# Per-buffer completion semaphores for the B/C row stores in the setup phase of a Mamba cross-attention and BitLinear FFN kernel

A Trainium2 kernel in raw Bass, reviewed for correctness before it was run.

## The reference

~~~python
import numpy as np
import jax
import jax.numpy as jnp
def _softmax(x, axis=-1):
    return jax.nn.softmax(x, axis=axis)
def _gelu(x):
    return jax.nn.gelu(x, approximate=True)
def _silu(x):
    return jax.nn.silu(x)
def _sigmoid(x):
    return jax.nn.sigmoid(x)
def _layernorm(x, axis=-1, eps=1e-05):
    m = jnp.mean(x, axis=axis, keepdims=True)
    v = jnp.var(x, axis=axis, keepdims=True)
    return (x - m) / jnp.sqrt(v + eps)
def _scatter_add(tgt, idx, src, axis=0):
    return tgt.at[idx].add(src)
def _segment_sum(src, seg, n):
    return jax.ops.segment_sum(src, seg, n)
kernel_name = 'mk_flamingo_gated_d1_seqx_r4_42acc5'
def setup_inputs(seed: int=0):
    np.random.seed(seed)
    _w = jnp.asarray
    def _rec_inputs():
        import jax
        import jax.numpy as jnp
        _rk = jax.random.key(seed)
        x = 2.818e-05 + 1 * jax.random.normal(jax.random.fold_in(_rk, 1), (4, 512, 512), jnp.float32)
        _lenS = 512 - jax.random.randint(jax.random.fold_in(_rk, 7), (4,), 0, max(1, 512 // 4) + 1, jnp.int32)
        _lenS2 = 512 - jax.random.randint(jax.random.fold_in(_rk, 8), (4,), 0, max(1, 512 // 4) + 1, jnp.int32)
        _ctx_1024P = jax.random.normal(jax.random.fold_in(_rk, 11), (4, 16, 256), jnp.float32)
        _ctx_1024c = jax.random.dirichlet(jax.random.fold_in(_rk, 511), 0.3 * jnp.ones((16,), jnp.float32), (4, 512))
        _ctx_1024t = jnp.einsum('bsk,bkd->bsd', _ctx_1024c, _ctx_1024P)
        _ctx_1024t = _ctx_1024t * jax.lax.rsqrt(jnp.mean(jnp.square(_ctx_1024t)) + 1e-12) * 0.953939
        ctx_1024 = 7.22013e-05 + 1.00017 * (_ctx_1024t + 0.3 * jax.random.normal(jax.random.fold_in(_rk, 611), (4, 512, 256), jnp.float32))
        _g = jax.random.normal(jax.random.fold_in(_rk, 9001), (2, 1), jnp.float32)
        _g = jnp.sign(_g) * jnp.maximum(jnp.abs(_g), 1.0) + (_g == 0) * 1.0
        g_xattn = _g[0]
        g_ffn = _g[1]
        return (x, ctx_1024, g_xattn, g_ffn)
    x, ctx_1024, g_xattn, g_ffn = _rec_inputs()
    def _L0_xattn_setup():
        import jax, jax.numpy as jnp
        import numpy as np
        B_, L_, D_MODEL = (4, 512, 256)
        D_STATE, D_CONV, EXPAND = (16, 4, 2)
        D_INNER = EXPAND * D_MODEL
        DT_RANK = (D_MODEL + 15) // 16
        def silu(x):
            return x * jax.nn.sigmoid(x)
        key = jax.random.key(seed)
        ks = jax.random.split(key, 10)
        f32 = jnp.float32
        hidden_states = jax.random.normal(ks[0], (B_, L_, D_MODEL), dtype=f32)
        z = jax.random.normal(ks[1], (B_, D_INNER, L_), dtype=f32)
        in_proj_w = jax.random.normal(ks[2], (D_INNER, D_MODEL), dtype=f32) * 0.02
        conv_w = jax.random.normal(ks[3], (D_INNER, 1, D_CONV), dtype=f32) * 0.1
        conv_b = jax.random.normal(ks[4], (D_INNER,), dtype=f32) * 0.02
        x_proj_w = jax.random.normal(ks[5], (DT_RANK + 2 * D_STATE, D_INNER), dtype=f32) * 0.02
        dt_proj_w = jax.random.uniform(ks[6], (D_INNER, DT_RANK), dtype=f32, minval=-DT_RANK ** (-0.5), maxval=DT_RANK ** (-0.5))
        dt = jnp.exp(jax.random.uniform(ks[7], (D_INNER,), dtype=f32, minval=np.log(0.001), maxval=np.log(0.1)))
        dt_proj_b = jnp.log(jnp.expm1(dt))
        A_log = jnp.log(jnp.broadcast_to(jnp.arange(1, D_STATE + 1, dtype=f32), (D_INNER, D_STATE)))
        D = jnp.ones((D_INNER,), f32)
        return {'hidden_states': hidden_states, 'z': z, 'in_proj_w': in_proj_w, 'conv_w': conv_w, 'conv_b': conv_b, 'x_proj_w': x_proj_w, 'dt_proj_w': dt_proj_w, 'dt_proj_b': dt_proj_b, 'A_log': A_log, 'D': D}
    _L0_xattn_all = _L0_xattn_setup()
    _L0_xattn_in = {k: v for k, v in _L0_xattn_all.items() if k in ('in_proj_w', 'conv_w', 'conv_b', 'x_proj_w', 'dt_proj_w', 'dt_proj_b', 'A_log', 'D')}
    del _L0_xattn_all
    def _L0_ffn_setup():
        import jax, jax.numpy as jnp
        import numpy as np
        EPS = 1e-05
        RMS_EPS = 1e-06
        def _rmsnorm(x):
            return x * jax.lax.rsqrt(jnp.mean(x * x, axis=-1, keepdims=True) + RMS_EPS)
        def _act_quant(x):
            scale = 127.0 / jnp.clip(jnp.max(jnp.abs(x), axis=-1, keepdims=True), EPS)
            q = jnp.round(jnp.clip(x * scale, -128.0, 127.0)) / scale
            return x + jax.lax.stop_gradient(q - x)
        def _weight_quant(w):
            scale = 1.0 / jnp.clip(jnp.mean(jnp.abs(w)), EPS)
            q = jnp.round(jnp.clip(w * scale, -1.0, 1.0)) / scale
            return w + jax.lax.stop_gradient(q - w)
        def _bitlinear(x, w):
            xq = _act_quant(_rmsnorm(x))
            wq = _weight_quant(w)
            return jnp.einsum('bsi,oi->bso', xq, wq)
        key = jax.random.key(seed)
        k1, k2, k3, k4 = jax.random.split(key, 4)
        B, S, D, F = (2, 512, 512, 2048)
        x = jax.random.normal(k1, (B, S, D), dtype=jnp.float32)
        w_gate = jax.random.normal(k2, (F, D), dtype=jnp.float32) * 0.02
        w_up = jax.random.normal(k3, (F, D), dtype=jnp.float32) * 0.02
        w_down = jax.random.normal(k4, (D, F), dtype=jnp.float32) * 0.02
        return {'x': x, 'w_gate': w_gate, 'w_up': w_up, 'w_down': w_down}
    _L0_ffn_all = _L0_ffn_setup()
    _L0_ffn_in = {k: v for k, v in _L0_ffn_all.items() if k in ('w_gate', 'w_up', 'w_down')}
    del _L0_ffn_all
    return {'x': x, 'ctx_1024': ctx_1024, 'g_xattn': g_xattn, 'g_ffn': g_ffn, 'L0_xattn_in_proj_w': _L0_xattn_in['in_proj_w'], 'L0_xattn_conv_w': _L0_xattn_in['conv_w'], 'L0_xattn_conv_b': _L0_xattn_in['conv_b'], 'L0_xattn_x_proj_w': _L0_xattn_in['x_proj_w'], 'L0_xattn_dt_proj_w': _L0_xattn_in['dt_proj_w'], 'L0_xattn_dt_proj_b': _L0_xattn_in['dt_proj_b'], 'L0_xattn_A_log': _L0_xattn_in['A_log'], 'L0_xattn_D': _L0_xattn_in['D'], 'L0_ffn_w_gate': _L0_ffn_in['w_gate'], 'L0_ffn_w_up': _L0_ffn_in['w_up'], 'L0_ffn_w_down': _L0_ffn_in['w_down']}
def reference(x, ctx_1024, g_xattn, g_ffn, L0_xattn_in_proj_w, L0_xattn_conv_w, L0_xattn_conv_b, L0_xattn_x_proj_w, L0_xattn_dt_proj_w, L0_xattn_dt_proj_b, L0_xattn_A_log, L0_xattn_D, L0_ffn_w_gate, L0_ffn_w_up, L0_ffn_w_down):
    import jax
    import jax.numpy as jnp
    def _L0_xattn_ref(hidden_states, z, in_proj_w, conv_w, conv_b, x_proj_w, dt_proj_w, dt_proj_b, A_log, D):
        import jax, jax.numpy as jnp
        import numpy as np
        B_, L_, D_MODEL = (4, 512, 256)
        D_STATE, D_CONV, EXPAND = (16, 4, 2)
        D_INNER = EXPAND * D_MODEL
        DT_RANK = (D_MODEL + 15) // 16
        def silu(x):
            return x * jax.nn.sigmoid(x)
        Bsz, L, _ = hidden_states.shape
        d_inner, _, d_conv = conv_w.shape
        dt_rank = dt_proj_w.shape[1]
        d_state = A_log.shape[1]
        x = jnp.einsum('bld,ed->bel', hidden_states, in_proj_w)
        xc = jax.lax.conv_general_dilated(x, conv_w, window_strides=(1,), padding=[(d_conv - 1, 0)], feature_group_count=d_inner, dimension_numbers=('NCH', 'OIH', 'NCH'))
        x = silu(xc + conv_b[None, :, None])
        x_dbl = jnp.einsum('bdl,ed->bel', x, x_proj_w)
        dt_low, Bm, Cm = jnp.split(x_dbl, [dt_rank, dt_rank + d_state], axis=1)
        dt = jnp.einsum('brl,dr->bdl', dt_low, dt_proj_w)
        dt = jax.nn.softplus(dt + dt_proj_b[None, :, None])
        A = -jnp.exp(A_log)
        dt_t = jnp.moveaxis(dt, -1, 0)
        B_t = jnp.moveaxis(Bm, -1, 0)
        C_t = jnp.moveaxis(Cm, -1, 0)
        u_t = jnp.moveaxis(x, -1, 0)
        def step(state, inp):
            d, b, c, u = inp
            dA = jnp.exp(d[..., None] * A)
            state = state * dA + (d * u)[..., None] * b[:, None, :]
            y = jnp.einsum('bdn,bn->bd', state, c)
            return (state, y)
        state0 = jnp.zeros((Bsz, d_inner, d_state), x.dtype)
        _, ys = jax.lax.scan(step, state0, (dt_t, B_t, C_t, u_t))
        y = jnp.moveaxis(ys, 0, 2)
        y = y + D[None, :, None] * x
        y = y * silu(z)
        return jnp.swapaxes(y, 1, 2)
    def _L0_ffn_ref(x, w_gate, w_up, w_down):
        import jax, jax.numpy as jnp
        import numpy as np
        EPS = 1e-05
        RMS_EPS = 1e-06
        def _rmsnorm(x):
            return x * jax.lax.rsqrt(jnp.mean(x * x, axis=-1, keepdims=True) + RMS_EPS)
        def _act_quant(x):
            scale = 127.0 / jnp.clip(jnp.max(jnp.abs(x), axis=-1, keepdims=True), EPS)
            q = jnp.round(jnp.clip(x * scale, -128.0, 127.0)) / scale
            return x + jax.lax.stop_gradient(q - x)
        def _weight_quant(w):
            scale = 1.0 / jnp.clip(jnp.mean(jnp.abs(w)), EPS)
            q = jnp.round(jnp.clip(w * scale, -1.0, 1.0)) / scale
            return w + jax.lax.stop_gradient(q - w)
        def _bitlinear(x, w):
            xq = _act_quant(_rmsnorm(x))
            wq = _weight_quant(w)
            return jnp.einsum('bsi,oi->bso', xq, wq)
        gate = jax.nn.silu(_bitlinear(x, w_gate))
        up = _bitlinear(x, w_up)
        return _bitlinear(gate * up, w_down)
    x = x + jnp.tanh(g_xattn[0]) * _L0_xattn_ref(ctx_1024, _layernorm(x, axis=-1), L0_xattn_in_proj_w, L0_xattn_conv_w, L0_xattn_conv_b, L0_xattn_x_proj_w, L0_xattn_dt_proj_w, L0_xattn_dt_proj_b, L0_xattn_A_log, L0_xattn_D)
    x = x + jnp.tanh(g_ffn[0]) * _L0_ffn_ref(_layernorm(x, axis=-1), L0_ffn_w_gate, L0_ffn_w_up, L0_ffn_w_down)
    return x
_drawn_inputs = setup_inputs
def setup_inputs(seed=0):
    import zlib
    import numpy as np
    out = dict(_drawn_inputs(seed))
    spreads = {'L0_xattn_D': (1.0, 0.6)}
    factors = {'L0_xattn_conv_b': 4.047,
     'L0_xattn_x_proj_w': 8.0,
     'L0_xattn_dt_proj_w': 8.0,
     'L0_xattn_dt_proj_b': 8.0,
     'L0_xattn_A_log': 8.0}
    for name, (base, spread) in spreads.items():
        noise = np.random.default_rng([zlib.crc32(name.encode()), seed]).standard_normal(out[name].shape)
        drawn = base * np.exp(spread * noise) if base else spread * noise
        out[name] = jnp.asarray(drawn.astype(out[name].dtype))
    for name, factor in factors.items():
        out[name] = (out[name] * factor).astype(out[name].dtype)
    return out
~~~

## The kernel before

This version failed with a semaphore race:

~~~text
SemaphoreRace: Activation (I-5423) waits for semaphore $108 c_bst >= 16, which can be met by SP (I-74) (incremented it to 16) and also by SP (I-78) (incremented it to 32): on hardware the wait may pass after either.
~~~

Parts that the change does not touch are left out, as marked.

~~~python
from contextlib import ExitStack
import concourse.bass as bass
from concourse import mybir
F32 = mybir.dt.float32
BF16 = mybir.dt.bfloat16
FP8 = mybir.dt.float8e4
ALU = mybir.AluOpType
ACT = mybir.ActivationFunctionType
AX = mybir.AxisListType.X
P = 128
BATCH, L, D = 4, 512, 512
DC = 256
NS = 16
RANK = 16
TAPS = 4
F = 2048
NT = D // P
UNITS = BATCH * NT
KC = DC // P
NPROJ = 64
BROW = 32
GW = 256
FC = F // GW
FK = F // P
WCH = 2048
NW = D * F // P // WCH
LN_EPS, RMS_EPS, Q_EPS = 1e-5, 1e-6, 1e-5
MAGIC = 1.5 * 2.0 ** 23
CH = 2
NCH = NS // CH
POOLED = (1, 3)
OWN = [n for n in range(NS) if n // CH not in POOLED]
NO = len(OWN)
NP = len(POOLED)
NDB = 4
NH = 3
DK = 3
DPARTS = -(-FK // DK)
HR = FK // 4
NB = 4
VE, RR, NMR, M2, XS, R2, SS, RH, M3, REC2, FAC, MH = range(12)
CS, EC, OSC = (14, 15), (16, 17), (18, 19)
ROOT_F = F ** 0.5
SEMAPHORES = """c_a c_small c_ctx0 c_ctx1 c_ctx2 c_ctx3 c_x c_w c_bst c_ust c_g0 c_g1 c_g2
    k_const k_acc k_lag2 k_tap k_conv k_u k_px k_xp k_rows k_tr k_xdT k_v k_dt k_st k_zs k_a
    k_abs k_abv k_ws k_wm k_p1 k_p3
    d_xz0 d_xz1 d_xr0 d_xr1 d_bbc0 d_bbc1 d_bbc2 d_bbc3 d_c0 d_c1 d_u0 d_u1 d_out0 d_out1
    s_ccur s_exp s_dbu s_scan s_mul s_pmul s_pytr s_cb s_ytr s_du s_skip s_skd s_zn s_zt s_sz s_szp s_szT s_y s_x1
    f_bn f_rr f_nm f_xn f_xs f_e f_xm f_xqp f_xqT f_gu f_t f_up f_a f_h f_sq f_mh f_rh f_hs f_hm
    f_hqp f_hqT f_dn f_o""".split()
def past(eng, sem, value):
    if value > 0:
        eng.wait_ge(sem, value)
def carve(area, at, cols, dt=F32):
    v = area[:, at:at + cols]
    return v if dt == F32 else v.bitcast(dt)
def build(nc, x, ctxT, g_x, g_f, w_in, w_conv, b_conv, w_xp, w_dt, b_dt, a_log, d_skip, w_gate, w_up, w_down,
          bc_rows, u_rows, out):
    with ExitStack() as stack:
        def sb(name, shape, dt=F32):
            return stack.enter_context(nc.sbuf_tensor(name, shape, dt))
        def ps(name, shape, dt=F32):
            return stack.enter_context(nc.psum_tensor(name, shape, dt))
        dt_all = sb("dt_all", [P, UNITS, L])
        x1 = dt_all[:, :, :].rearrange("p s (t c) -> p s t c", t=NT)
        u_all = sb("u_all", [P, UNITS, L])
        u_in = [u_all[:, i, :] for i in range(2)]
        c_bc = [u_all[:, 2 + CH * j:2 + CH * j + CH, :] for j in range(NP)]
        hp = [u_all[:, 2 + CH * (NP + j):2 + CH * (NP + j) + CH, :] for j in range(NP)]
        t_buf = [u_all[:, 10 + i // 2, GW * (i % 2):GW * (i % 2) + GW] for i in range(NB)]
        up_buf = [u_all[:, 12 + i // 2, GW * (i % 2):GW * (i % 2) + GW] for i in range(NB)]
        one_row = sb("one_row", [P, 1])
        wq_gu = sb("wq_gu", [P, NT, FC, 2, GW], FP8)
        wq_dn = sb("wq_dn", [P, FK, D], FP8)
        ident = sb("ident", [P, P])
        ones = sb("ones", [P, P])
        neg_half = sb("neg_half", [P, UNITS])
        neg_magic = sb("neg_magic", [P, 1])
        a_raw = sb("a_raw", [P, NT, NS])
        a_neg = sb("a_neg", [P, NT, NS])
        d_raw = sb("d_raw", [P, NT])
        g_raw = sb("g_raw", [P, 2])
        tgate = sb("tgate", [P, 2])
        w_sum = sb("w_sum", [P, 3 * NW])
        w_mean = sb("w_mean", [P, 3])
        w_inv = sb("w_inv", [P, 3])
        k_gate = sb("k_gate", [P, 1])
        k_prod = sb("k_prod", [P, 1])
        k_out = sb("k_out", [P, 1])
        z_mv = sb("z_mv", [P, UNITS, 2])
        z_rstd = sb("z_rstd", [P, UNITS])
        z_nmr = sb("z_nmr", [P, UNITS])
        xdT = sb("xdT", [P, BATCH, NT, 2 * NS])
        c_cur = sb("c_cur", [P, NT, NS])
        zn = sb("zn", [P, L])
        zt = sb("zt", [P, L])
        szT = sb("szT", [P, NT * P])
        st_x = sb("st_x", [P, UNITS, 6])
        w_xp_sb = sb("w_xp_sb", [P, NT, NPROJ])
        w_cv = sb("w_cv", [P, NT, TAPS])
        b_cv = sb("b_cv", [P, NT])
        b_bc = sb("b_bc", [P, NS, L])
        area_f = sb("area_f", [P, NW * WCH])
        area_s = sb("area_s", [P, 10752])
        h_main = carve(area_f, 0, F)
        hqT = [carve(area_f, 2048 + 1024 * i, F // 2, BF16).rearrange("p (k t) -> p k t", t=P) for i in range(2)]
        xn = carve(area_f, 4608, D)
        xqT = [carve(area_f, 5120 + 256 * i, D // 2, BF16).rearrange("p (k t) -> p k t", t=P) for i in range(2)]
        o_buf = [carve(area_f, 5632 + D * i, D) for i in range(2)]
        st6 = carve(area_f, 6656, 6)
        mv = carve(area_f, 6664, 2)
        sm = carve(area_f, 6672, 32)
        sq_out = carve(area_f, 6704, F // 2, BF16)
        h_late = carve(area_s, 0, F)
        db = [carve(area_s, 1024 * i, 1024).rearrange("p (n l) -> p n l", n=CH) for i in range(NDB)]
        h_st = [carve(area_s, 4096 + L * i, L) for i in range(NH)]
        p_st = [carve(area_s, 5632 + L * i, L) for i in range(NH)]
        du = [carve(area_s, 7168 + L * i, L) for i in range(2)]
        du_skip = carve(area_s, 8192, L)
        xz = [carve(area_s, 8704 + L * i, L) for i in range(2)]
        xr = [carve(area_s, 9728 + L * i, L) for i in range(2)]
        stage = [b_bc[:, :, :].rearrange("p n l -> p (n l)"), area_f[:, :], area_f[:, :]]
        ctx_sb = carve(area_s, 0, 4096).rearrange("p (b k l) -> p b k l", b=BATCH, k=KC)
        xc = [carve(area_s, 4096 + L * i, L) for i in range(4)] + [zn[:, :]]
        w_in_sb = carve(area_s, 6144, 1024).rearrange("p (k e) -> p k e", k=KC)
        xb = [carve(area_s, 8704 + L * i, L) for i in range(4)] + [carve(area_s, 7168, L)]
        w_dt_sb = carve(area_s, 8192, L)
        rows = [zt[:, :], szT[:, :]]
        pA = ps("pA", [P, 2, 512])
        pC = ps("pC", [P, 2, 512])
        pY = ps("pY", [P, 512])
        pG = [ps("pG0", [P, 512]), ps("pG1", [P, 512])]
        pT = ps("pT", [P, 512])
        px = [pA[:, 0, :], pA[:, 1, :], pC[:, 0, :], pC[:, 1, :]]
        pv = [pG[i % 2][:, :] for i in range(2 * NT)] + px + [pG[0][:, :], pG[1][:, :], px[0], px[1]]
        p_late = px
        p_mean = (pY[:, 2 * P:], pG[1][:, :], pG[0][:, :])
        S = {n: stack.enter_context(nc.semaphore(n)) for n in SEMAPHORES}
        block = stack.enter_context(nc.Block())
        def ternary(m, c):
            return wq_gu[:, c, :, m, :] if m < 2 else wq_dn[:, NT * c:NT * c + NT, :]
        def as_ternary(m, v):
            return v.rearrange("p (c f) -> p c f", f=GW if m < 2 else D)
        def raw(m, c):
            return stage[m][:, c * WCH:(c + 1) * WCH]
        abs_out = wq_dn[:, 0:2 * NT, :].rearrange("p k d -> p (k d)").bitcast(BF16)
        def gate_bank(c):
            return pG[(c + 1) % 2]
        def h_of(t):
            return h_main if t < UNITS - NT or t % 2 else h_late
        def tile_x1(t):
            return x1[:, (t // NT) * NT:(t // NT) * NT + NT, t % NT, :]
        def col(i):
            return sm[:, i:i + 1]
        @block.sync
        def _(sp):
            def store_bc(b):
                sp.wait_ge(S["k_rows"], b + 1)
                sp.dma_start(bc_rows[b], rows[b % 2][BROW:NPROJ, :]).then_inc(S["c_bst"], 16)
            def store_u(b):
                sp.wait_ge(S["k_u"], NT * b + NT)
                sp.dma_start(u_rows[NT * b:NT * b + NT].rearrange("s p l -> p s l"), u_all[:, NT * b:NT * b + NT, :]).then_inc(S["c_ust"], 16)
            def load_u(s):
                past(sp, S["s_du"], s - 1)
                past(sp, S["s_skip"], s - 1)
                sp.dma_start(u_in[s % 2], u_rows[s]).then_inc(S[f"d_u{s % 2}"], 16)
            def load_c(b):
                for j in range(NP):
                    past(sp, S["s_pmul"], (b * NT - 1) * NP + j + 1)
                    n = NS + CH * POOLED[j]
                    sp.dma_start(c_bc[j], bc_rows[b, n:n + CH, :].partition_broadcast(P)).then_inc(S[f"d_c{j}"], 16)
            def load_unit(s):
                b, t, j = s // NT, s % NT, s % 2
                past(sp, S["s_zn"], s - 1)
                past(sp, S["s_x1"], s - 1)
                sp.dma_start(xz[j], x[b, t * P:(t + 1) * P, :]).then_inc(S[f"d_xz{j}"], 16)
                sp.dma_start(xr[j].rearrange("p (t c) -> p t c", t=NT),
                             x[b, :, t * P:(t + 1) * P].rearrange("(t p) c -> p t c", p=P)).then_inc(S[f"d_xr{j}"], 16)
            def load_b(b):
                for q in range(4):
                    past(sp, S["s_dbu"], (b * NT - 1) * NCH + 2 * q + 2)
                    sp.dma_start(b_bc[:, 4 * q:4 * q + 4, :], bc_rows[b, 4 * q:4 * q + 4, :].partition_broadcast(P)).then_inc(S[f"d_bbc{q}"], 16)
            def store(t):
                sp.wait_ge(S["f_o"], t + 1)
                sp.dma_start(out[t // NT, (t % NT) * P:(t % NT + 1) * P, :], o_buf[t % 2]).then_inc(S[f"d_out{t % 2}"], 16)
            def load_ctx(b):
                sp.dma_start(ctx_sb[:, b, :, :], ctxT[b].rearrange("(k p) l -> p k l", p=P)).then_inc(S[f"c_ctx{b}"], 16)
            load_ctx(0)
            sp.dma_start(w_in_sb, w_in.rearrange("(k p) e -> p k e", p=P)).then_inc(S["c_small"], 16)
            sp.dma_start(w_cv[:, :, :], w_conv).then_inc(S["c_small"], 16)
            sp.dma_start(b_cv[:, :], b_conv).then_inc(S["c_small"], 16)
            sp.dma_start(a_raw[:, :, :], a_log).then_inc(S["c_a"], 16)
            load_ctx(1)
            load_ctx(2)
            sp.wait_ge(S["k_const"], 1)
            sp.dma_start(w_xp_sb[:, :, 0:RANK], w_xp[:, 0:RANK].rearrange("(t p) n -> p t n", p=P)).then_inc(S["c_w"], 16)
            sp.dma_start(w_xp_sb[:, :, BROW:NPROJ], w_xp[:, RANK:RANK + 2 * NS].rearrange("(t p) n -> p t n", p=P)).then_inc(S["c_w"], 16)
            sp.dma_start(w_dt_sb[0:RANK, :], w_dt).then_inc(S["c_w"], 16)
            sp.dma_start(w_dt_sb[RANK:RANK + 1, :], b_dt.rearrange("(a n) -> a n", a=1)).then_inc(S["c_w"], 16)
            sp.dma_start(d_raw[:, :], d_skip).then_inc(S["c_w"], 16)
            sp.dma_start(g_raw[:, 0:1], g_x.rearrange("(a n) -> a n", a=1).partition_broadcast(P)).then_inc(S["c_w"], 16)
            sp.dma_start(g_raw[:, 1:2], g_f.rearrange("(a n) -> a n", a=1).partition_broadcast(P)).then_inc(S["c_w"], 16)
            load_ctx(3)
            sp.dma_start(stage[0].rearrange("p (k f) -> p k f", k=NT), w_gate.rearrange("(k p) f -> p k f", p=P)).then_inc(S["c_g0"], 16)
            sp.dma_start(dt_all[:, :, :], x.rearrange("b (t p) f -> p (b t) f", p=P)).then_inc(S["c_x"], 16)
            sp.dma_start(stage[1].rearrange("p (k f) -> p k f", k=NT), w_up.rearrange("(k p) f -> p k f", p=P)).then_inc(S["c_g1"], 16)
            store_u(0)
            store_bc(0)
            store_u(1)
            store_bc(1)
            store_u(2)
            store_bc(2)
            store_u(3)
            sp.wait_ge(S["k_p3"], NW)
            sp.wait_ge(S["c_bst"], 16)
            load_b(0)
            sp.wait_ge(S["k_conv"], UNITS)
            load_unit(0)
            load_unit(1)
            store_bc(3)
            sp.wait_ge(S["c_bst"], 16 * BATCH)
            sp.wait_ge(S["c_ust"], 16 * BATCH)
            sp.wait_ge(S["k_xp"], BATCH)
            load_u(0)
            load_u(1)
            load_c(0)
            load_unit(2)
            load_u(2)
            sp.wait_ge(S["k_p3"], 2 * NW)
            sp.dma_start(stage[2].rearrange("p (k d) -> p k d", k=FK), w_down.rearrange("(k p) d -> p k d", p=P)).then_inc(S["c_g2"], 16)
            load_unit(3)
            load_u(3)
            for s in range(NT, UNITS):
                load_unit(s)
                load_u(s)
                if s % NT == 0:
                    load_b(s // NT)
                    load_c(s // NT)
                if s >= 7:
                    store(s - 7)
            for t in range(UNITS - 7, UNITS):
                store(t)
            sp.wait_ge(S["d_out0"], 16 * UNITS // 2)
            sp.wait_ge(S["d_out1"], 16 * UNITS // 2)
        @block.tensor
        def _(pe):
            def project(i):
                b, t = i // NT, i % NT
                if t == 0:
                    pe.wait_ge(S[f"c_ctx{b}"], 16)
                past(pe, S["k_tap"], i - 3)
                for k in range(KC):
                    mm = pe.matmul(px[i % 4], w_in_sb[:, k, t * P:(t + 1) * P], ctx_sb[:, b, k, :], start=(k == 0), stop=(k == KC - 1))
                mm.then_inc(S["k_px"], 1)
            def w_total(m):
                if m < 2:
                    pe.wait_ge(S["k_abv"], NW * m + NW)
                else:
                    pe.wait_ge(S["k_abs"], NW)
                pe.matmul(p_mean[m][:, 0:NW], ones[:, :], w_sum[:, NW * m:NW * m + NW], start=True, stop=True).then_inc(S["k_ws"], 1)
            def x_proj(b):
                pe.wait_ge(S["k_u"], NT * b + NT)
                past(pe, S["k_rows"], b)
                for k in range(NT):
                    mm = pe.matmul(pT[0:NPROJ, :], w_xp_sb[:, k, :], u_all[:, b * NT + k, :], start=(k == 0), stop=(k == NT - 1))
                mm.then_inc(S["k_xp"], 1)
            def rows_transpose(b):
                pe.wait_ge(S["k_rows"], b + 1)
                past(pe, S["k_xdT"], b)
                for t in range(NT):
                    mm = pe.transpose(pY[:, 2 * NS * t:2 * NS * (t + 1)], rows[b % 2][BROW:NPROJ, t * P:(t + 1) * P], ident[BROW:NPROJ, BROW:NPROJ])
                mm.then_inc(S["k_tr"], 1)
            def dt_proj(i):
                b, t = i // NT, i % NT
                pe.wait_ge(S["k_rows"], b + 1)
                if i < 2 * NT:
                    past(pe, S["k_dt"], i - 1)
                elif i < 3 * NT:
                    pe.wait_ge(S["k_tap"], NT + i + 1)
                else:
                    pe.wait_ge(S["k_dt"], 2 * NT if t < 2 else 2 * NT + t - 1)
                pe.matmul(pv[i], w_dt_sb[0:RANK + 1, t * P:(t + 1) * P], rows[b % 2][0:RANK + 1, :], start=True, stop=True).then_inc(S["k_v"], 1)
            pe.wait_ge(S["c_small"], 48)
            for i in range(2 * NT):
                project(i)
            pe.wait_ge(S["k_const"], 7)
            pe.wait_ge(S["c_w"], 7 * 16)
            x_proj(0)
            project(8)
            project(9)
            rows_transpose(0)
            project(10)
            project(11)
            x_proj(1)
            dt_proj(0)
            dt_proj(1)
            rows_transpose(1)
            w_total(0)
            x_proj(2)
            project(12)
            for j in range(1, NT):
                dt_proj(2 * j)
                dt_proj(2 * j + 1)
                project(12 + j)
            rows_transpose(2)
            for t in range(NT):
                dt_proj(2 * NT + t)
            x_proj(3)
            for t in range(NT):
                dt_proj(3 * NT + t)
            rows_transpose(3)
            pe.wait_ge(S["k_dt"], UNITS)
            pe.wait_ge(S["k_xdT"], BATCH)
            def c_bcast(s, n):
                m = OWN.index(n)
                if m == 0:
                    pe.wait_ge(S["s_ccur"], s + 1)
                past(pe, S["s_mul"], s * NO + m - 1)
                for k in range(NT):
                    mm = pe.transpose(pC[:, m % 2, k * P:(k + 1) * P], c_cur[:, k, n:n + 1].to_broadcast([P, P]), ident[:, :])
                mm.then_inc(S["s_cb"], 1)
            def y_part(src, first=False, last=False):
                for k in range(NT):
                    mm = pe.matmul(pY[:, k * P:(k + 1) * P], src[:, k * P:(k + 1) * P], ident[:, :], is_transpose=True,
                                   start=(first and k == 0), stop=(last and k == NT - 1), skip_group_check=True)
                return mm
            def y_sum(s, n):
# ... lines 328 to 454 left out
            gp.wait_ge(S["k_st"], 2 * UNITS)
            gp.tensor_scalar(z_rstd[:, :], z_mv[:, :, 1], LN_EPS, None, ALU.add).then_inc(S["k_zs"], 1)
            gp.wait_ge(S["k_zs"], 1)
            gp.tensor_tensor(z_rstd[:, :], z_rstd[:, :], neg_half[:, :], ALU.pow).then_inc(S["k_zs"], 1)
            gp.wait_ge(S["k_zs"], 2)
            gp.tensor_tensor(z_nmr[:, :], z_mv[:, :, 0], z_rstd[:, :], ALU.mult).then_inc(S["k_zs"], 1)
            gp.wait_ge(S["k_zs"], 3)
            gp.tensor_scalar(z_nmr[:, :], z_nmr[:, :], -1.0, None, ALU.mult).then_inc(S["k_zs"], 1)
            def residual(s):
                gp.wait_ge(S["s_y"], s + 1)
                gp.wait_ge(S[f"d_xr{s % 2}"], (s // 2) * 16 + 16)
                gp.tensor_tensor(dt_all[:, s, :], szT[:, :], xr[s % 2], ALU.add).then_inc(S["s_x1"], 1)
            def z_gate(s):
                gp.wait_ge(S["s_zt"], s + 1)
                gp.tensor_tensor(zt[:, :], zt[:, :], zn[:, :], ALU.mult).then_inc(S["s_sz"], 1)
            def x_rstd(t):
                gp.wait_ge(S["f_bn"], 3 * t + 3)
                past(gp, S["f_xn"], t)
                gp.tensor_tensor(col(RR), col(VE), neg_half[:, 0:1], ALU.pow).then_inc(S["f_rr"], 1)
                gp.wait_ge(S["f_rr"], t + 1)
                gp.tensor_scalar(col(NMR), mv[:, 0:1], col(RR), -1.0, ALU.mult, ALU.mult).then_inc(S["f_nm"], 1)
            def h_rstd(t):
                gp.wait_ge(S["f_sq"], 2 * t + 2)
                past(gp, S["f_hs"], 4 * t)
                gp.tensor_tensor(col(RH), col(SS), neg_half[:, 0:1], ALU.pow).then_inc(S["f_rh"], 1)
            def dt_u(s):
                gp.wait_ge(S[f"d_u{s % 2}"], (s // 2) * 16 + 16)
                past(gp, S["s_dbu"], s * NCH - NCH)
                gp.wait_ge(S["k_dt"], 1 if s == 0 else UNITS)
                gp.tensor_tensor(du[s % 2], dt_all[:, s, :], u_in[s % 2], ALU.mult).then_inc(S["s_du"], 1)
            def times_c(s, j):
                gp.wait_ge(S[f"d_c{j}"], (s // NT) * 16 + 16)
                gp.wait_ge(S["s_scan"], s * NS + CH * POOLED[j] + CH)
                gp.tensor_tensor(hp[j], hp[j], c_bc[j], ALU.mult).then_inc(S["s_pmul"], 1)
            def times_b(s, c):
                if c == 0:
                    gp.wait_ge(S["s_du"], s + 1)
                if c % 2 == 0:
                    gp.wait_ge(S[f"d_bbc{c // 2}"], (s // NT) * 16 + 16)
                past(gp, S["s_scan"], s * NS + CH * (c - NDB) + CH)
                gp.tensor_tensor(db[c % NDB], du[s % 2].rearrange("p (a l) -> p a l", a=1).to_broadcast([P, CH, L]),
                                 b_bc[:, CH * c:CH * c + CH, :], ALU.mult).then_inc(S["s_dbu"], 1)
            def times_up(t, c):
                gp.wait_ge(S["f_a"], FC * t + c + 1)
                gp.tensor_tensor(h_of(t)[:, c * GW:(c + 1) * GW], t_buf[c % NB], up_buf[c % NB], ALU.mult).then_inc(S["f_h"], 1)
            dt_u(0)
            gp.wait_ge(S["k_px"], UNITS)
            for c in range(NDB):
                times_b(0, c)
            for s in range(UNITS):
                t1, t2 = s - NT, s - NT - 1
                for n in range(NS + 1):
                    if n == 0 and s > 0:
                        residual(s - 1)
                    if n == 0 and t2 >= 0:
                        times_up(t2, FC - 2)
                        times_up(t2, FC - 1)
                    if n == 1 and t1 >= 0:
                        x_rstd(t1)
                    if n in (1, 3, 5, 7):
                        times_b(s, NDB + n // 2)
                    if n == 2:
                        z_gate(s)
                    if n == 2 and t2 >= 0:
                        h_rstd(t2)
                    if n == CH * POOLED[0] + 2:
                        times_c(s, 0)
                    if n == CH * POOLED[1] + 2:
                        times_c(s, 1)
                    if n == 8 and s + 1 < UNITS:
                        dt_u(s + 1)
                    if n in (9, 11, 13, 15) and s + 1 < UNITS:
                        times_b(s + 1, (n - 9) // 2)
                    if n >= 11 and t1 >= 0:
                        times_up(t1, n - 11)
            residual(UNITS - 1)
            t = UNITS - NT
            times_up(t - 1, FC - 2)
            times_up(t - 1, FC - 1)
            x_rstd(t)
            h_rstd(t - 1)
            x_rstd(t + 1)
            for t in range(UNITS - NT + 1, UNITS + 1):
                if t + 1 < UNITS:
                    x_rstd(t + 1)
                h_rstd(t - 1)
        @block.scalar
        def _(act):
            def w_abs(m, c):
                past(act, S["k_abs"], c)
                act.activation(abs_out, raw(m, c), ACT.Abs, accum_out=w_sum[:, NW * m + c:NW * m + c + 1], saturate=False).then_inc(S["k_abs"], 1)
            def w_sign(m, c):
                act.wait_ge(S["k_p1"], NW * m + c + 1)
                act.activation(ternary(m, c), as_ternary(m, raw(m, c)), ACT.Sign, bias=neg_magic[:, :], saturate=False).then_inc(S["k_p3"], 1)
            def conv_start(i):
                t = i % NT
                act.wait_ge(S["k_px"], i + 1)
                past(act, S["k_u"], i - 4)
                act.activation(xc[i % 5], px[i % 4], ACT.Identity, scale=w_cv[:, t, TAPS - 1:TAPS], bias=b_cv[:, t:t + 1]).then_inc(S["k_acc"], 1)
                act.activation(xb[i % 5][:, 1:L], px[i % 4][:, 0:L - 1], ACT.Copy, scale=w_cv[:, t, TAPS - 2:TAPS - 1]).then_inc(S["k_acc"], 1)
            def silu(i):
                act.wait_ge(S["k_conv"], i + 1)
                act.activation(u_all[:, i, :], xc[i % 5], ACT.Silu).then_inc(S["k_u"], 1)
            def rows_out(b):
                act.wait_ge(S["k_xp"], b + 1)
                if b >= 2:
                    act.wait_ge(S["c_bst"], 16 * (b - 1))
                    act.wait_ge(S["k_v"], NT * (b - 1))
                    act.wait_ge(S["k_tr"], b - 1)
                act.activation(rows[b % 2][0:NPROJ, :], pT[0:NPROJ, :], ACT.Identity, bias=one_row[0:NPROJ, :]).then_inc(S["k_rows"], 1)
            def softplus(i):
                act.wait_ge(S["k_v"], i + 1)
                act.wait_ge(S["k_st"], i + 1)
                act.activation(dt_all[:, i, :], pv[i], ACT.Softplus).then_inc(S["k_dt"], 1)
            act.wait_ge(S["c_a"], 16)
            act.activation(a_raw[:, :, :], a_raw[:, :, :], ACT.Exp).then_inc(S["k_a"], 1)
            act.wait_ge(S["c_small"], 48)
            for i in range(0, 2 * NT, 2):
                conv_start(i)
                conv_start(i + 1)
                if i:
                    silu(i - 2)
                    silu(i - 1)
            act.wait_ge(S["k_const"], 8)
            rows_out(0)
            conv_start(8)
            conv_start(9)
            silu(6)
            silu(7)
            act.wait_ge(S["c_w"], 7 * 16)
            act.activation(tgate[:, :], g_raw[:, :], ACT.Tanh).then_inc(S["k_a"], 1)
            conv_start(10)
            conv_start(11)
            silu(8)
            silu(9)
            rows_out(1)
            silu(10)
            silu(11)
            softplus(0)
            softplus(1)
            conv_start(12)
            rows_out(2)
            for j in range(1, NT):
                softplus(2 * j)
                softplus(2 * j + 1)
                conv_start(12 + j)
            for t in range(NT):
                silu(3 * NT + t)
            for c in range(NW):
                w_sign(0, c)
            for t in range(NT):
                softplus(2 * NT + t)
            rows_out(3)
            for t in range(NT):
                softplus(3 * NT + t)
            act.wait_ge(S["c_bst"], 16 * BATCH)
            act.wait_ge(S["k_xdT"], BATCH)
            act.wait_ge(S["k_a"], 3)
            act.wait_ge(S["k_zs"], 4)
            def w_scale(m, c):
                act.wait_ge(S["k_wm"], 3 * m + 3)
                act.wait_ge(S["k_ws"], m + 1)
                act.activation(raw(m, c), raw(m, c), ACT.Copy, scale=w_inv[:, m:m + 1], bias=MAGIC).then_inc(S["k_p1"], 1)
            def normalise(t):
                act.wait_ge(S["f_nm"], t + 1)
                past(act, S["f_xqp"], t)
                act.activation(xn.rearrange("p (a c) -> p a c", a=NT), tile_x1(t), ACT.Identity, scale=col(RR), bias=col(NMR)).then_inc(S["f_xn"], 1)
            def scale_x(t):
                act.wait_ge(S["f_xs"], 4 * t + 4)
                act.activation(xn, xn, ACT.Copy, scale=col(XS), bias=MAGIC).then_inc(S["f_xm"], 1)
                past(act, S["f_sq"], 2 * t - 2)
                past(act, S["f_e"], 2 * t)
                act.activation(col(R2), col(XS), ACT.Square).then_inc(S["f_e"], 1)
                act.wait_ge(S["f_e"], 2 * t + 1)
                act.activation(col(EC[t % 2]), col(R2), ACT.Square, scale=k_prod[:, :]).then_inc(S["f_e"], 1)
            def copy_xqT(t, bank):
                act.wait_ge(S["f_xqp"], t + 1)
                past(act, S["f_gu"], FC * (t - 1))
                act.activation(xqT[t % 2], bank.rearrange("p (k t) -> p k t", t=P), ACT.Copy, bias=-MAGIC).then_inc(S["f_xqT"], 1)
            def gate_tanh(t, c, with_up):
                act.wait_ge(S["f_gu"], FC * t + c + 1)
                past(act, S["f_h"], FC * t + c - NB + 1)
                act.activation(t_buf[c % NB], gate_bank(c)[:, 0:GW], ACT.Tanh, scale=col(CS[t % 2])).then_inc(S["f_t"], 1)
                if with_up:
                    act.activation(up_buf[c % NB], gate_bank(c)[:, GW:2 * GW], ACT.Copy).then_inc(S["f_up"], 1)
            def squares(t):
                act.wait_ge(S["f_h"], FC * t + FC)
                past(act, S["f_rh"], t)
                act.activation(sq_out, h_of(t), ACT.Square, accum_out=col(SS)).then_inc(S["f_sq"], 1)
                act.wait_ge(S["f_sq"], 2 * t + 1)
                act.wait_ge(S["f_e"], 2 * t + 2)
                act.activation(col(SS), col(SS), ACT.Identity, bias=col(EC[t % 2])).then_inc(S["f_sq"], 1)
            def scale_h(t, r):
                act.wait_ge(S["f_hs"], 4 * t + 4)
                quarter = h_of(t)[:, 4 * r * P:(4 * r + 4) * P]
                act.activation(quarter, quarter, ACT.Copy, scale=col(FAC), bias=MAGIC).then_inc(S["f_hm"], 1)
            def copy_hqT(t, r, banks):
                act.wait_ge(S["f_hqp"], HR * t + r + 1)
                past(act, S["f_dn"], t - 1)
                act.activation(hqT[t % 2][:, 4 * r:4 * r + 4, :], banks[r % len(banks)].rearrange("p (k t) -> p k t", t=P),
                               ACT.Copy, bias=-MAGIC).then_inc(S["f_hqT"], 1)
            def exponential(s, n):
                past(act, S["s_scan"], s * NS + n - 1)
                act.activation(pA[:, n % 2, :], dt_all[:, s, :], ACT.Exp, scale=a_neg[:, s % NT, n:n + 1]).then_inc(S["s_exp"], 1)
            def z_norm(s):
                act.wait_ge(S[f"d_xz{s % 2}"], (s // 2) * 16 + 16)
                past(act, S["s_szp"], s)
                act.activation(zn[:, :], xz[s % 2], ACT.Identity, scale=z_rstd[:, s:s + 1], bias=z_nmr[:, s:s + 1]).then_inc(S["s_zn"], 1)
                act.wait_ge(S["s_zn"], s + 1)
                act.activation(zt[:, :], zn[:, :], ACT.Tanh, scale=0.5).then_inc(S["s_zt"], 1)
            def z_copy(s):
                act.wait_ge(S["s_szp"], s + 1)
                past(act, S["s_x1"], s)
                act.activation(szT[:, :], pT[:, :], ACT.Copy, scale=tgate[:, 0:1]).then_inc(S["s_szT"], 1)
            def skip(s):
                act.wait_ge(S[f"d_u{s % 2}"], (s // 2) * 16 + 16)
                past(act, S["s_skd"], s)
                act.activation(du_skip, u_in[s % 2], ACT.Copy, scale=d_raw[:, s % NT:s % NT + 1]).then_inc(S["s_skip"], 1)
            two = (pG[1], pG[0])
            for s in range(UNITS):
                t1, t2 = s - NT, s - NT - 1
                exponential(s, 0)
                past(act, S["s_cb"], s * NO)
                act.activation(c_cur[:, :, :], xdT[:, s // NT, :, NS:2 * NS], ACT.Copy).then_inc(S["s_ccur"], 1)
                for n in range(NS):
                    if n + 1 < NS:
                        exponential(s, n + 1)
                    if n == 0 and t2 >= 0:
                        gate_tanh(t2, FC - 2, True)
                        gate_tanh(t2, FC - 1, True)
                    if n == 0:
                        z_norm(s)
                    if n == 9:
                        z_copy(s)
                    if n == 14:
                        skip(s)
                    if n == 2 and t1 >= 0:
                        normalise(t1)
                    if n == 4 and t1 >= 0:
                        scale_x(t1)
                    if n == 6 and t1 >= 0:
                        copy_xqT(t1, pG[0])
                    if n == 1 and t2 >= 0:
                        squares(t2)
                    if 4 <= n < 8 and t2 >= 0:
                        scale_h(t2, n - 4)
                    if n == 6 and t2 >= 0:
                        copy_hqT(t2, 0, two)
                    if n == 8 and t2 >= 0:
                        copy_hqT(t2, 1, two)
                        copy_hqT(t2, 2, two)
                    if n == 10 and t2 >= 0:
                        copy_hqT(t2, 3, two)
                    if n >= 10 and t1 >= 0:
                        gate_tanh(t1, n - 10, True)
                    if s == 0 and n >= 4 and n % 2 == 0 and n < 4 + 2 * NW:
                        w_scale(1, n // 2 - 2)
                    if s == 1 and n % 2 == 0 and n < 2 * NW:
                        w_sign(1, n // 2)
                    if s == 2 and n % 2 == 1 and n < 1 + 2 * NW:
                        if n == 1:
                            act.wait_ge(S["c_g2"], 16)
                        w_abs(2, n // 2)
                    if s == 3 and n % 2 == 0 and n < 2 * NW:
# ... lines 719 to 769 left out
        def _(dve):
            dve.wait_ge(S["c_small"], 48)
            def lag(i, far):
                t = i % NT
# ... lines 774 to 787 left out
            def x_stats(i):
                dve.wait_ge(S["c_x"], 16)
                dve.bn_stats(st_x[:, i, :], dt_all[:, i, :]).then_inc(S["k_st"], 1)
            def rows_copy(b):
# ... lines 792 to 839 left out
            rows_copy(3)
            dve.wait_ge(S["c_ust"], 16 * BATCH)
            dve.wait_ge(S["k_xp"], BATCH)
            dve.wait_ge(S["k_dt"], UNITS)
            dve.wait_ge(S["k_a"], 3)
# ... lines 845 to 972 left out
_OUT = (BATCH, L, D)
def kernel(**inputs):
# ... lines 975 to 999 left out
    aps = [nc.dram_tensor(n, v.shape, F32, kind="ExternalInput").ap() for n, v in arrays.items()]
    bc_rows = nc.dram_tensor("bc_rows", (BATCH, 2 * NS, L), F32, kind="Internal").ap()
    u_rows = nc.dram_tensor("u_rows", (UNITS, P, L), F32, kind="Internal").ap()
    out = nc.dram_tensor("out", _OUT, F32, kind="ExternalOutput").ap()
    build(nc, *aps, bc_rows, u_rows, out)
    r = run_bass_kernel_spmd(nc, [arrays], core_ids=[0])
    return r.results[0]["out"]
~~~

## The change

The projected B and C rows of each batch are staged in two alternating SBUF buffers, `rows[b % 2]`, and stored to `bc_rows` in DRAM. The single store semaphore `c_bst` is replaced by one per staging buffer, `c_bst0` and `c_bst1`. A wait for buffer reuse, or for a batch's rows in DRAM, then counts only the stores out of that buffer. Waits that need all four stores now ask for 32 on both semaphores.

~~~diff
--- before.py
+++ after.py
@@ -40,9 +40,9 @@
 NB = 4
 VE, RR, NMR, M2, XS, R2, SS, RH, M3, REC2, FAC, MH = range(12)
 CS, EC, OSC = (14, 15), (16, 17), (18, 19)
 ROOT_F = F ** 0.5
-SEMAPHORES = """c_a c_small c_ctx0 c_ctx1 c_ctx2 c_ctx3 c_x c_w c_bst c_ust c_g0 c_g1 c_g2
+SEMAPHORES = """c_a c_small c_ctx0 c_ctx1 c_ctx2 c_ctx3 c_x c_w c_bst0 c_bst1 c_ust c_g0 c_g1 c_g2
     k_const k_acc k_lag2 k_tap k_conv k_u k_px k_xp k_rows k_tr k_xdT k_v k_dt k_st k_zs k_a
     k_abs k_abv k_ws k_wm k_p1 k_p3
     d_xz0 d_xz1 d_xr0 d_xr1 d_bbc0 d_bbc1 d_bbc2 d_bbc3 d_c0 d_c1 d_u0 d_u1 d_out0 d_out1
     s_ccur s_exp s_dbu s_scan s_mul s_pmul s_pytr s_cb s_ytr s_du s_skip s_skd s_zn s_zt s_sz s_szp s_szT s_y s_x1
@@ -155,9 +155,9 @@
         @block.sync
         def _(sp):
             def store_bc(b):
                 sp.wait_ge(S["k_rows"], b + 1)
-                sp.dma_start(bc_rows[b], rows[b % 2][BROW:NPROJ, :]).then_inc(S["c_bst"], 16)
+                sp.dma_start(bc_rows[b], rows[b % 2][BROW:NPROJ, :]).then_inc(S[f"c_bst{b % 2}"], 16)
             def store_u(b):
                 sp.wait_ge(S["k_u"], NT * b + NT)
                 sp.dma_start(u_rows[NT * b:NT * b + NT].rearrange("s p l -> p s l"), u_all[:, NT * b:NT * b + NT, :]).then_inc(S["c_ust"], 16)
             def load_u(s):
@@ -211,15 +211,16 @@
             store_u(2)
             store_bc(2)
             store_u(3)
             sp.wait_ge(S["k_p3"], NW)
-            sp.wait_ge(S["c_bst"], 16)
+            sp.wait_ge(S["c_bst0"], 16)
             load_b(0)
             sp.wait_ge(S["k_conv"], UNITS)
             load_unit(0)
             load_unit(1)
             store_bc(3)
-            sp.wait_ge(S["c_bst"], 16 * BATCH)
+            sp.wait_ge(S["c_bst0"], 32)
+            sp.wait_ge(S["c_bst1"], 32)
             sp.wait_ge(S["c_ust"], 16 * BATCH)
             sp.wait_ge(S["k_xp"], BATCH)
             load_u(0)
             load_u(1)
@@ -557,9 +558,9 @@
                 act.activation(u_all[:, i, :], xc[i % 5], ACT.Silu).then_inc(S["k_u"], 1)
             def rows_out(b):
                 act.wait_ge(S["k_xp"], b + 1)
                 if b >= 2:
-                    act.wait_ge(S["c_bst"], 16 * (b - 1))
+                    act.wait_ge(S[f"c_bst{b % 2}"], 16)
                     act.wait_ge(S["k_v"], NT * (b - 1))
                     act.wait_ge(S["k_tr"], b - 1)
                 act.activation(rows[b % 2][0:NPROJ, :], pT[0:NPROJ, :], ACT.Identity, bias=one_row[0:NPROJ, :]).then_inc(S["k_rows"], 1)
             def softplus(i):
@@ -606,9 +607,10 @@
                 softplus(2 * NT + t)
             rows_out(3)
             for t in range(NT):
                 softplus(3 * NT + t)
-            act.wait_ge(S["c_bst"], 16 * BATCH)
+            act.wait_ge(S["c_bst0"], 32)
+            act.wait_ge(S["c_bst1"], 32)
             act.wait_ge(S["k_xdT"], BATCH)
             act.wait_ge(S["k_a"], 3)
             act.wait_ge(S["k_zs"], 4)
             def w_scale(m, c):
~~~

## The check

The check is the build for the chip, then a run in the instruction-level simulator with its race detector on. The run must end, and the outputs must be finite and agree with the reference within bounds. The ways it can end:

A. it passes
B. a data race: two accesses to the same memory (SBUF, PSUM or DRAM) that nothing orders, a PSUM bank conflict among them
C. a semaphore race: a wait that different increments can meet, or an increment or clear that is not ordered with a wait and can change what the wait sees
D. deadlock or hang: instructions wait on each other for ever, whether the build finds the cycle, the simulator stops, or the run times out
E. NaN or inf turns up in an output or on the way
F. wrong values: finite, but they differ from the reference by more than the check allows
G. a read of memory that was never written or still holds another tile's data, or an access out of bounds
H. the build refuses the kernel: no space, an operand or instruction that the hardware rules do not allow, or a check of the builder such as low-precision accumulation
I. the chip stops the program with an error

## The review, before the run

**Increments of the new semaphores.** `store_bc` adds 16 to `c_bst{b % 2}`. Batches 0 and 2 take `c_bst0` to 16 and 32; batches 1 and 3 do the same for `c_bst1`. The final waits on SP and Activation ask for 32 on each, so every store is needed and no other increment can stand in.

**Reuse wait in `rows_out(b)`.** For b=2, Activation waits `c_bst0 >= 16`. The only other increment is store 2, which SP issues after `k_rows >= 3`, and `rows_out(2)` itself raises `k_rows` to 3. Store 2 is therefore ordered after this wait. For b=3 the same holds with `c_bst1`, store 3 and `k_rows >= 4`. The reported race, store 0 against store 1 on one semaphore, is gone.

**SP wait before `load_b(0)`: least trust.** `sp.wait_ge(S["c_bst0"], 16)` stands after `store_bc(2)` in SP's stream, so store 2 may be in flight or already finished. The value may be anything from 16 to 32 when the wait passes.
- Store 2 cannot supply the first 16. Store 0's completion is seen by Activation in `rows_out(2)`, then passes through `k_rows` 3 to SP before store 2 is issued.
- The increments are totally ordered and SP already holds store 0's completion when it reaches this wait.
- A detector that follows transitive order accepts this. One that only asks whether a later DMA increment is ordered with the wait would object.

**Other uses of the rows buffers.**
- PE reads: `rows_out` waits `k_v >= NT * (b - 1)` and `k_tr >= b - 1`. That is 4 and 1 for b=2, and 8 and 2 for b=3, exactly the readers of the older batch.
- Reuse as `zt` and `szT`: Activation first waits both stores at 32 and `k_xdT >= 4`; its last softplus has waited `k_v >= 16`. Safe.

**Deadlock.**
- `rows_out(2)` needs `k_v` 4. `dt_proj(2)` and `dt_proj(3)` need `k_dt` 1 and 2, from `softplus(0)` and `softplus(1)` earlier in Activation's stream.
- `store_bc(0)` and `store_bc(1)` need only `k_rows` 1 and 2 and early `k_u` values.
- `rows_out(3)` needs `c_bst1` 16, and `store_bc(1)` precedes everything on SP that waits for late Activation work. No cycle.

**Early loads.**
- `load_b(0)` overwrites `stage[0]` only after `k_p3 >= NW`, when the four sign passes have read it. Its source `bc_rows[0]` is complete.
- `load_unit(0)` and `load_unit(1)` overwrite the `xb` area after `k_conv >= UNITS`.
- `load_u(0)` and `load_c(0)` follow both `c_bst` waits, `c_ust >= 64` and `k_xp >= 4`. Safe.

**PSUM in the tail of setup.**
- `dt_proj(8..11)` take the `px` banks after `k_tap` 13..16, when taps 12..15 are done.
- `dt_proj(12)` and `dt_proj(13)` wait for eight softplus reads; 14 and 15 wait for `k_dt` 9 and 10. These match the bank reuse.
- `w_total(0)` shares bank `pY` with the row transposes. Its order against the Vector engine's reads lies in lines left out, and the change does not alter it.

**Other shared DMA semaphores.** `c_ust`, `c_small` and `c_w` are waited only at full count in the visible code. In the `d_xz`, `d_xr`, `d_u`, `d_bbc` and `d_c` families, the next load is gated on work that follows the previous wait.

**Names and resources.** Every visible use of `c_bst` is renamed. A leftover in the omitted lines would be a KeyError, but only SP and Activation need this semaphore. The list has 92 names; with `c_bst` at $108 in ninth place they end near 191, below 256.

**Numerics and memory.** No operand, shape or arithmetic changes, and no buffer moves.

The remaining risk is what the earlier stop may have hidden later in the run.

A 0.66, B 0.10, C 0.13, D 0.03, E 0.01, F 0.04, G 0.01, H 0.02, I 0.00

Forecast: A

## The result

The version failed with a data race.

~~~text
RaceCondition: Single-core race (core 0)
WRITE(pA) without proper synchronization with prior op READ(pA) which is Activation instruction #73, but this WRITE is only synchronized with Activation instructions through #70.
Prior Instruction I-5497 : ACT Activation wait:S[k_st]>=15 out=[dt.float32@dt_all_set+7168:[[8192, 128], [1, 512]]] in=[dt.float32@pA_set:[[1024, 128], [1, 512]], 0, 1, 0] func=ActivationFunctionType.Softplus  update:S[k_dt]++1
Current Instruction I-5506 : ACT Activation wait:S[k_zs]>=4 out=[dt.float32@pA_set:[[1024, 128], [1, 512]]] in=[dt.float32@dt_all_set:[[8192, 128], [1, 512]], 0, dt.float32@a_neg_set:[[64, 128], [1, 1]], 0] func=ActivationFunctionType.Exp  update:S[s_exp]++1
~~~

## The repair

A later version passed the same check. Against the failing version:

~~~diff
--- before.py
+++ after.py
@@ -605,18 +605,19 @@
                 w_sign(0, c)
             for t in range(NT):
                 softplus(2 * NT + t)
             rows_out(3)
             for t in range(NT):
                 softplus(3 * NT + t)
             act.wait_ge(S["c_bst0"], 32)
             act.wait_ge(S["c_bst1"], 32)
             act.wait_ge(S["k_xdT"], BATCH)
+            act.wait_ge(S["k_dt"], UNITS)
             act.wait_ge(S["k_a"], 3)
             act.wait_ge(S["k_zs"], 4)
             def w_scale(m, c):
                 act.wait_ge(S["k_wm"], 3 * m + 3)
                 act.wait_ge(S["k_ws"], m + 1)
                 act.activation(raw(m, c), raw(m, c), ACT.Copy, scale=w_inv[:, m:m + 1], bias=MAGIC).then_inc(S["k_p1"], 1)
             def normalise(t):
                 act.wait_ge(S["f_nm"], t + 1)
                 past(act, S["f_xqp"], t)
~~~

## Why

**The bank.** `pv` ends with `+ px + [pG[0][:, :], pG[1][:, :], px[0], px[1]]`. Entries 14 and 15 are therefore `px[0]` and `px[1]`, which are `pA[:, 0, :]` and `pA[:, 1, :]`. The call `softplus(14)` reads `pA[:, 0, :]`. Activation's first main-loop instruction, `exponential(0, 0)`, writes `pA[:, n % 2, :]` with n=0, which is the same bank.

**The two instructions.** The prior one waits `k_st>=15`, so i + 1 = 15. It writes `dt_all_set+7168`, and 7168 / 512 = 14, so it is `softplus(14)`. The current one reads `dt_all` and `a_neg` at offset 0 and writes `pA` at offset 0, so it is `exponential(0, 0)`.

**The numbers 73 and 70.** Activation instructions can be counted in code order:
- The first `Exp` and the eight conv starts with six silus reach 23, and `rows_out(0)` is 24.
- Two conv starts and two silus reach 30, `Tanh` is 31, two more conv starts and two silus reach 37, and `rows_out(1)` is 38.
- Two silus and two softplus reach 42, `conv_start(12)` reaches 44, and `rows_out(2)` is 45.
- The j loop adds 12, to 57. Four silus make 61, and four `w_sign` (NW = 4) make 65.
- `softplus(8)` to `softplus(11)` are 66 to 69, and `rows_out(3)` is 70.
- `softplus(12)` to `softplus(15)` are 71 to 74, so `exponential(0, 0)` is 75.

**Why the order reaches only 70.** Between 74 and 75 Activation waits on `c_bst0`, `c_bst1`, `k_xdT`, `k_a` and `k_zs`. `c_bst1` at 32 needs `store_bc(3)`, which waits `k_rows` 4, raised by `rows_out(3)`, #70. The tool says that no wait reaches further. `softplus` signals its completion on `k_dt`, and Activation does not wait for that before #75. The guard inside the function emits nothing, because `past(act, S["s_scan"], s * NS + n - 1)` has the value -1 for the first call and 0 for n=1. The call `exponential(0, 1)` thus has the same gap against `softplus(15)`. The run stopped before reporting it.

**Relation to the change.** The split of `c_bst` did not create this. The old `act.wait_ge(S["c_bst"], 16 * BATCH)` also depended only on the four stores, hence on #70. The earlier version failed at a reuse wait of `c_bst >= 16`, which is in `rows_out(2)`, #45. The later gap was not reported until that was gone. The new version's run reports no semaphore race.

**The repair.** Its one line is `act.wait_ge(S["k_dt"], UNITS)`. In the printed code only `softplus` increments `k_dt`, once per unit, so 16 means that all sixteen softplus have completed. That orders the reads by #73 and #74 before the writes by `exponential(0, 0)` and `exponential(0, 1)`. All sixteen increments come from instructions earlier in Activation's own stream, so the wait adds no cycle. It orders the two accesses on completion rather than hiding them from the detector, and the later version passed.

**Not settled.** The lines left out hold part of the work behind `k_xdT`, `k_a` and `k_zs`, so the exact reach of these waits rests on the tool's statement.

## On a chip

No run or measurement shown settles this. The PSUM page of the Trainium skill says ScalarE's queue is strict FIFO, and here `softplus(15)` stands between the read and the write. The VectorE page measures stale data for a read after a write on the same engine without a semaphore, and one intervening VectorE instruction removed it there, so harm from this write after a read looks unlikely but is not excluded.

## The review in hindsight

The review missed the fault and gave B 0.10. The omission is in its tail-of-setup paragraph, after this line: "14 and 15 wait for `k_dt` 9 and 10. These match the bank reuse." The statement is right for `dt_proj` as the writer of `px`. The check ended there and did not follow `pA` to its next writer after `softplus(14)` and `softplus(15)`.

For `pA[:, 0, :]` that writer is `exponential(0, 0)`, in printed code. Two things showed the gap. First, `past(act, S["s_scan"], s * NS + n - 1)` emits no wait for n=0 or n=1 in the first unit. Second, PE and Vector each wait `k_dt` at `UNITS` before the main loop, while Activation's list of five waits leaves it out. The review names no wait that orders these reads before those writes.

Its closing remark, that the earlier stop may have hidden something later, was the right suspicion but was not pursued to this bank. The place it trusted least, `c_bst0` at 16 on SP, drew no report in this run, and the line is unchanged in the version that passed.

## What to carry to other kernels

When a run stops at an early race, code after that point has not been cleared, so check it afresh and not only the changed lines. At a phase boundary, list for each PSUM bank the last reader of the old phase and the first writer of the new one, and find a completion wait between them even when both run on the same engine. Evaluate guards such as `past(...)` at the first trips, where a value of zero or less emits no wait at all.
